# A change to a kernel

A Trainium2 kernel in raw Bass. Each change is traced through the code before it is run; then its result is given, and at the end why.

## The inputs

From the reference program:

~~~python
kernel_name = 'mk_gnn_preln_d4_gnn_r16_2e2a41'
~~~

The reference program's inputs, by name, type and shape:

~~~text
x: float32 [625, 768]
src: int32 [10000]
dst: int32 [10000]
edge_type_3: int32 [10000]
node_type_3: int32 [625]
L0_gnn_W1: float32 [768, 2048]
L0_gnn_a1_src: float32 [4, 512]
L0_gnn_a1_dst: float32 [4, 512]
L0_gnn_b1: float32 [2048]
L0_gnn_W2: float32 [2048, 768]
L0_gnn_a2_src: float32 [1, 768]
L0_gnn_a2_dst: float32 [1, 768]
L0_gnn_b2: float32 [768]
L1_gnn_W1: float32 [768, 2048]
L1_gnn_att_src1: float32 [4, 512]
L1_gnn_att_dst1: float32 [4, 512]
L1_gnn_b1: float32 [2048]
L1_gnn_W2: float32 [2048, 768]
L1_gnn_att_src2: float32 [1, 768]
L1_gnn_att_dst2: float32 [1, 768]
L1_gnn_b2: float32 [768]
L2_gnn_node_emb: float32 [3, 128]
L2_gnn_w_rel1: float32 [3, 896, 896]
L2_gnn_w_root1: float32 [896, 896]
L2_gnn_b1: float32 [896]
L2_gnn_w_rel2: float32 [3, 896, 768]
L2_gnn_w_root2: float32 [896, 768]
L2_gnn_b2: float32 [768]
L2_gnn_w_rel3: float32 [3, 768, 768]
L2_gnn_w_root3: float32 [768, 768]
L2_gnn_b3: float32 [768]
L3_gnn_W1: float32 [768, 768]
L3_gnn_a_src1: float32 [8, 96]
L3_gnn_a_dst1: float32 [8, 96]
L3_gnn_b1: float32 [768]
L3_gnn_W2: float32 [768, 768]
L3_gnn_a_src2: float32 [1, 768]
L3_gnn_a_dst2: float32 [1, 768]
L3_gnn_b2: float32 [768]
~~~

## The kernel

This version passes the check below. Parts that the changes do not touch are left out, as marked.

~~~python
import numpy as np
import concourse.bass as bass
from concourse import mybir
from contextlib import ExitStack
F32, F32R, F16, BF16 = mybir.dt.float32, mybir.dt.float32r, mybir.dt.float16, mybir.dt.bfloat16
U16, I32 = mybir.dt.uint16, mybir.dt.int32
ALU, ACT, AX = mybir.AluOpType, mybir.ActivationFunctionType, mybir.AxisListType
N, D, E, R, TD = 625, 768, 10000, 3, 128
NT = 5
P = N // NT
NP = 628
HC = NP // 2
ET = E // P
BANK = 512
SLOTS = 4
STAGES, PAIRS = 3, 5
AHEAD = PAIRS - 1
WMAX = 384
SLOPE, EPS, ABSENT, FLOOR = 0.2, 1e-5, -1e37, -1e30
PASSES = ((0, 0), (0, 1), (1, 0))
GAT_HEADS = {0: (4, 512), 1: (4, 512), 3: (8, 96)}
RGCN_IN = {1: 7, 2: 7, 3: 6}
RGCN_CHUNKS = {1: ((0, 384), (384, 256), (640, 256)), 2: ((0, 384), (384, 384)), 3: ((0, 384), (384, 384))}
SCRATCH = 512
class Signals:
    def __init__(self, sems, known):
        self.sems, self.known, self.counts, self.seen = sems, known, dict.fromkeys(sems, 0), {}
    def up(self, name, *key, by=1):
        self.counts[name] += by
        self.seen[key] = (name, self.counts[name])
        return self.sems[name], by
    def same(self, key, *other):
        self.seen[other] = self.seen[key]
    def at(self, *key):
        name, value = self.known.get(key, (next(iter(self.sems)), 1))
        return self.sems[name], value
def groups(w):
    return ((0, 4, 256), (4, 1, 256)) if w <= 256 else ((0, 2, BANK), (2, 2, BANK), (4, 1, BANK))
# ... lines 39 to 101 left out
                        yield ("norm_T", 3, d - 1)
    yield ("norm_T", 3, NT - 1)
def steps():
    for d in range(NT):
        yield ("load_x", d)
        if d:
            yield ("norm_T", 0, d - 1)
    yield ("norm_T", 0, NT - 1)
    for d in range(NT):
        yield ("count", d)
    yield from gat_steps(0)
    yield from gat_steps(1)
    yield from rgcn_steps()
    yield ("graph_again",)
    yield from gat_steps(3)
# ... lines 117 to 142 left out
def build(nc, I, out, known):
    ctx = ExitStack()
    with ctx:
        STEPS = list(steps())
        tiles_of = weight_tiles(I)
# ... lines 148 to 150 left out
            W += tiles_of.get(s, [])
        wend = {s: first_tile[s] + len(tiles_of.get(s, [])) for s in STEPS}
        names = ["psum_filled", "psum_free_dve", "psum_free_act", "weights_used", "weights_hi", "weights_lo",
                 "hi_ready", "lo_ready", "rows_used", "onehot_used", "norm_stats", "norm_rows", "norm_scale", "input_hi",
                 "input_lo", "scores_step", "score_rows", "exp_ready", "prob_step", "prob_ready", "prob_read",
                 "att_hi", "att_lo", "elu_step", "elu_relu", "elu_exp", "x2_hi", "x2_lo", "dve_step", "onehot",
                 "count_step", "graph", "pool_const", "pool_step", "x_added", "embed", "embed_hi", "mean_step"]
        dmas = ([f"weight_in{i}" for i in range(STAGES)] + [f"x_in{i}" for i in range(2)]
                + [f"x_out{i}" for i in range(2)] + [f"att_vec{i}" for i in range(2)]
                + ["edges_in", "bias_in", "bias2_in", "small_in", "counts_out0", "counts_out1", "counts_in", "graph_out0",
                   "graph_out1", "graph_in"])
        sems = {n: ctx.enter_context(nc.semaphore(n)) for n in names + dmas}
        G = Signals(sems, known)
        up, at = G.up, G.at
        base = -(-nc.sbuf_base // 32) * 32
        def sb(name, shape, dt, off):
            off = -(-off // 32) * 32
            return nc.alloc_sbuf_tensor_at(name, shape, dt, offset=base + off)
        tile_b = 2 * NP * 4
        XB = sb("XB", [128, 7, 2, NP], F32R, 0)
        o1 = 7 * tile_b
        XA = sb("XA", [128, 9, 2, NP], F32R, o1)
        og = o1 + 9 * tile_b
        def sg(name, shape, dt, size):
            nonlocal og
            t = sb(name, shape, dt, og)
            og += -(-size // 32) * 32
            return t
        Hg = sg("Hg", [P, NT, 2, 1024], F32R, NT * 2 * 1024 * 4)
        AT = sg("AT", [P, NT, 2, NP], F32R, NT * 2 * NP * 4)
        oprob = og
        prob = sg("prob", [P, NT, NP], F32, NT * NP * 4)
        Cg = sg("Cg", [P, NT, NP], U16, NT * NP * 2)
# ... lines 184 to 200 left out
        MT = sb("MT", [P, R, NT, 2, NP], F32R, ol); ol += R * NT * 2 * NP * 4
# ... lines 202 to 205 left out
        oc = o1
        def sc(name, shape, dt, size):
            nonlocal oc
            t = sb(name, shape, dt, oc)
            oc += -(-size // 32) * 32
            return t
        CW = R * N + 1
        iota32 = sc("iota32", [P, CW], I32, CW * 4)
        iota16 = sc("iota16", [P, CW], F16, CW * 2)
        srcs = sc("srcs", [P, 3, CW], F16, 3 * CW * 2)
        dsts = sc("dsts", [P, 3, 128], F16, 3 * 256)
        cr = sc("cr", [P, 2, CW], U16, 2 * CW * 2)
        cn = sc("cn", [P, 2, NP], U16, 2 * NP * 2)
        edge32 = sc("edge32", [P, 3, ET], I32, 3 * ET * 4)
        edgef = sc("edgef", [P, 3, ET], F32, 3 * ET * 4)
        cnt = sc("cnt", [P, NT, R], F32, 60)
        cnt1 = sc("cnt1", [P, NT, R], F32, 60)
        got = sc("got", [P, NT, R], F32, 60)
        oa = -(-max(og, ol) // 32) * 32
        def sa(name, shape, dt, size):
            nonlocal oa
            t = sb(name, shape, dt, oa)
            oa += -(-size // 32) * 32
            return t
# ... lines 230 to 239 left out
        ident = sa("ident", [128, 128], F32, 512)
# ... lines 241 to 256 left out
        x_scr = nc.dram_tensor("x_scratch", [3, N, D], F32).ap()
        cr_scr = nc.dram_tensor("relation_counts", [N, CW], U16).ap()
        cn_scr = nc.dram_tensor("edge_counts", [N, NP], U16).ap()
        ps = ctx.enter_context(nc.psum_tensor("ps", [128, SLOTS * 2 * BANK], F32))
        fill_of, seq, user = {}, [0], {}
        def slot(q):
            s0 = q % SLOTS * 2 * BANK
            return ps[:, s0:s0 + 2 * BANK]
        def halves(q, rows, n=HC):
            return slot(q).rearrange("p (c n) -> p c n", c=2)[:rows, :, :n]
        def h2(ap):
            return ap.rearrange("p (c n) -> p c n", c=2)
        def source(s):
            if s[0] == "project":
                return [(XB, k, 128) for k in range(6)]
            if s[0] == "project2":
                if s[1] == 3:
                    return [(XA, k, 96) for k in range(8)]
                return [(XA, k, 128) if k < 9 else (XB, k - 9, 128) for k in range(16)]
            return [((XB if s[1] == 2 else XA), k, 128) for k in range(RGCN_IN[s[1]])]
        def source_ready(s, k):
            if s[0] == "project":
                return ("input lo", s[1], NT - 1)
            if s[0] == "project2":
                return ("x2 lo", s[1], k) if s[1] == 3 else ("x2 lo", s[1], k // 4, k % 4)
            if s[1] == 1:
                return ("embed lo",) if k == 6 else ("input lo", 2, NT - 1)
            c = next(c for c, (f0, w) in enumerate(RGCN_CHUNKS[s[1] - 1]) if f0 <= 128 * k < f0 + w)
            return ("stage lo", s[1] - 1, c, k - RGCN_CHUNKS[s[1] - 1][c][0] // 128)
        def row_dest(s, s0, n, part, w):
            if s[0] == "project":
                c0 = s[2] * w % 1024
                return Hg[:, s0:s0 + n, part, c0:c0 + w]
            if s[0] == "project2":
                return Hg[:, s0:s0 + n, part, s[2] * w:s[2] * w + w]
            return Hl[:, s0:s0 + n, s[3], part, :w]
        def psum_rows(q, n, pitch, w):
            return slot(q)[:P, :n * pitch].rearrange("p (n c) -> p n c", n=n)[:, :, :w]
        gat_projects = [s for s in STEPS if s[0] in ("project", "project2")]
        loads_x = [s for s in STEPS if s[0] in ("load_x", "output", "combine_rows")]
        def pieces(s):
            if s[0] == "project" and s[1] == 3:
                return [(4 * s[2] + i, 96 * i, 96) for i in range(4)]
            return [(s[2] if s[0] == "project2" else s[2] % 2, 0, s[3])]
        def last_piece(s):
            _, l, h = s
            heads = GAT_HEADS[l][0]
            if h == heads:
                return ("project2", l, 2, 256)
            return ("project", l, 2 * h + 1, 256) if l < 3 else ("project", l, h // 4, 384)
# ... lines 307 to 321 left out
        def agg_key(l, h, f):
            return (l, h, f) if l < 3 else (l, h)
        def x2_place(l, h, f):
            if l == 3:
                return XA, h
            i = 4 * h + f
            return (XA, i) if i < 9 else (XB, i - 9)
        block = ctx.enter_context(nc.Block())
        @block.tensor
        def _(pe):
            mm = nc.tensor.matmul
            def acquire(*key):
                q = seq[0]
                seq[0] += 1
                fill_of[key] = q
                if q % SLOTS in user:
                    pe.wait_ge(*at("free", user[q % SLOTS]))
                user[q % SLOTS] = q
                return q
            pe.wait_ge(*at("ident",))
            for s in STEPS:
# ... lines 343 to 378 left out
                elif kind in ("attention_T", "mean_T"):
                    M = prob if kind == "attention_T" else mean
# ... lines 381 to 403 left out
                elif kind == "output":
# ... lines 405 to 408 left out
                    for c in range(2):
                        for t in range(NT):
                            for i, (a, b) in enumerate(PASSES):
                                last = mm(halves(q, P, 384)[:, c, :], AT[:, t, a, P * d:P * d + P],
                                          Hg[:, t, b, 384 * c:384 * c + 384],
                                          start=t == 0 and i == 0, stop=t == NT - 1 and i == 2)
                    last.then_inc(*up("psum_filled", "filled", *s))
                elif kind == "norm_T":
                    q = acquire(*s)
                    pe.wait_ge(*at("norm rows", *s[1:]))
                    for k in range(6):
                        c0 = k * P if k < 3 else BANK + (k - 3) * P
                        last = nc.tensor.transpose(slot(q)[:, c0:c0 + P], hn[:, 128 * k:128 * k + 128], ident[:P, :P])
                    last.then_inc(*up("psum_filled", "filled", *s))
                elif kind == "count":
                    seq[0] += seq[0] % 2
                    q = acquire(*s, 0)
                    acquire(*s, 1)
                    d = s[1]
                    o = ps[:P, q % SLOTS * 2 * BANK:q % SLOTS * 2 * BANK + 4 * BANK]
                    for t in range(ET):
                        n = d * ET + t
                        pe.wait_ge(*at("onehot", n))
                        for c in range(4):
                            c1 = min(BANK * c + BANK, R * N)
                            last = mm(o[:, BANK * c:c1], dsts[:, n % 3, :P], srcs[:, n % 3, BANK * c:c1],
                                      start=t == 0, stop=t == ET - 1)
                        if t == ET - 1:
                            last.then_inc(*up("psum_filled", "filled", *s))
                            G.same(("filled", *s), "onehot used", n)
                        else:
                            last.then_inc(*up("onehot_used", "onehot used", n))
                elif kind == "embed":
                    q = acquire(*s)
                    pe.wait_ge(*at("embed operands",))
                    for c in range(2):
                        for a in range(2):
                            last = mm(halves(q, TD)[:, c, :], emh[:, a, :], nth[:, HC * c:HC * c + HC],
                                      start=a == 0, stop=a == 1)
                    last.then_inc(*up("psum_filled", "filled", *s))
                elif kind == "combine":
                    _, i, c, f = s
# ... lines 451 to 502 left out
        def _(sp):
            loaded = [0]
            def load_weights(upto):
                while loaded[0] < min(upto, len(W)):
                    n = loaded[0]
                    ap, rows, w = W[n]
                    if n >= STAGES:
                        sp.wait_ge(*at("weights lo", n - STAGES))
                    sp.dma_start(stage[:rows, n % STAGES, :w], ap).then_inc(
                        *up(f"weight_in{n % STAGES}", "weights in", n, by=16))
                    loaded[0] += 1
            sp.dma_start(edge32[:, :, :], I["edges"]).then_inc(*up("edges_in", "edges in", by=16))
            for s in STEPS:
                if s[0] == "count":
                    d = s[1]
                    sp.wait_ge(*at("relation counts", d))
                    sp.dma_start(cr_scr[P * d:P * d + P, :R * N], cr[:, d % 2, :R * N]).then_inc(
                        *up(f"counts_out{d % 2}", "counts out", d, by=16))
                    sp.wait_ge(*at("edge counts", d))
                    sp.dma_start(cn_scr[P * d:P * d + P, :], cn[:, d % 2, :]).then_inc(
                        *up(f"graph_out{d % 2}", "graph out", d, by=16))
                load_weights(wend[s] + AHEAD + STAGES)
            for d in (NT - 2, NT - 1):
                sp.wait_ge(*at("graph out", d))
                sp.wait_ge(*at("counts out", d))
        @block.gpsimd
        def _(pool):
            split = [0]
            def split_lo(upto):
                while split[0] < min(upto, len(W)):
                    n = split[0]
                    _, rows, w = W[n]
                    pool.wait_ge(*at("weights hi", n))
                    nc.gpsimd.tensor_tensor(pairs[:rows, n % PAIRS, 1, :w], stage[:rows, n % STAGES, :w],
                                            pairs[:rows, n % PAIRS, 0, :w].bitcast(F32), ALU.subtract).then_inc(
                        *up("weights_lo", "weights lo", n))
                    split[0] += 1
            nc.gpsimd.memset(ident[:, :], 0.0).then_inc(*up("pool_const", "zeros"))
            pool.wait_ge(*at("zeros"))
            nc.gpsimd.affine_select(out=ident[:, :], in_=ident[:, :], compare_op=ALU.not_equal, fill=1.0, base=0,
                                    pattern=[[-1, 128]], channel_multiplier=1).then_inc(*up("pool_const", "ident"))
            nc.gpsimd.iota(iota32[:, :], pattern=[[1, CW]], base=0, channel_multiplier=0).then_inc(
                *up("pool_const", "iota"))
            nc.gpsimd.memset(mhalf[:, :], -0.5).then_inc(*up("pool_const", "mhalf"))
            pool.wait_ge(*at("mhalf"))
            def root(n):
                b = n % 2
                pool.wait_ge(*at("norm stats", n))
                nc.gpsimd.tensor_scalar(ve[:, b, :], mv[:, b, 1:2], EPS, 1.0, ALU.add, ALU.mult).then_inc(
                    *up("pool_step", "variance", n))
                pool.wait_ge(*at("variance", n))
                nc.gpsimd.tensor_tensor(rstd[:, b, :], ve[:, b, :], mhalf[:, :], ALU.pow).then_inc(
                    *up("norm_scale", "norm scale", n))
            for s in STEPS:
                if s in norm_of:
                    root(norm_order[norm_of[s]])
                elif s == ("embed",):
                    nc.gpsimd.iota(rii[:, :], pattern=[[0, 1]], base=0, channel_multiplier=1).then_inc(
                        *up("pool_step", "relation ids"))
                elif s in tiles_of:
                    split_lo(wend[s] + AHEAD)
        @block.scalar
        def _(act):
            A = nc.scalar.activation
            split = [0]
            def split_hi(upto):
                while split[0] < min(upto, len(W)):
                    n = split[0]
                    _, rows, w = W[n]
                    act.wait_ge(*at("weights in", n))
                    if n >= PAIRS:
                        act.wait_ge(*at("weights used", n - PAIRS))
                    A(pairs[:rows, n % PAIRS, 0, :w], stage[:rows, n % STAGES, :w], ACT.Copy).then_inc(
                        *up("weights_hi", "weights hi", n))
                    split[0] += 1
# ... lines 578 to 594 left out
            def load_vectors(i):
                s = gat_projects[i]
                if i >= 2:
                    act.wait_ge(*at("vectors read", i - 2))
                w = s[3]
                for v, name in enumerate(("a1", "a2")[s[0] == "project2"] + x for x in ("src", "dst")):
                    src = I[f"{name}_{s[1]}"][s[2] * w:s[2] * w + w]
                    act.dma_start(ab[:, i % 2, v, :w], src.partition_broadcast(P)).then_inc(
                        *up(f"att_vec{i % 2}", "vectors in", i, v, by=16))
            def store_x(i, ap, dst):
                act.dma_start(dst, ap).then_inc(*up(f"x_out{i % 2}", "x stored", i, by=16))
            def norm_rows(n, x_ap):
                b = n % 2
                act.wait_ge(*at("norm shift", n))
                if n:
                    act.wait_ge(*at("filled", "norm_T", *norm_list[n - 1]))
                act.wait_ge(*at("norm scale", n))
                A(hn[:, :], x_ap, ACT.Relu, bias=nb[:, b, :], scale=rstd[:, b, :]).then_inc(
                    *up("norm_rows", "norm rows", *norm_list[n]))
            def row_hi(s, w):
                for g, (s0, ns, pitch) in enumerate(groups(w)):
                    act.wait_ge(*at("filled", "rows", s, g))
                    A(row_dest(s, s0, ns, 0, w), psum_rows(fill_of["rows", s, g], ns, pitch, w), ACT.Copy).then_inc(
                        *up("hi_ready", "rows hi", s, g))
            def transposed_hi(s, j, dest, name):
                q = fill_of[(*s, j)]
                act.wait_ge(*at("filled", *s, j))
                for half, c0, n in ((0, 0, 3 * P), (1, 3 * P, 2 * P)):
                    A(dest[:, c0:c0 + n], slot(q)[:P, half * BANK:half * BANK + n], ACT.Copy).then_inc(
                        *up("att_hi", name + " hi", *s[1:], j, half))
            act.dma_start(b1t[:, :16], I["b1_0"]).then_inc(*up("bias_in", "b1 in", 0, by=16))
            load_x(0)
            for s in STEPS:
# ... lines 628 to 633 left out
                    if s[1] == NT - 1:
                        load_vectors(0)
                        load_vectors(1)
                elif kind == "norm_T":
                    l, d = s[1:]
                    X = XA if l == 2 else XB
                    act.wait_ge(*at("filled", *s))
                    A(X[:, 0:6, 0, P * d:P * d + P].rearrange("p (b k) c -> p b k c", b=2),
                      halves(fill_of[s], 128, 3 * P).rearrange("p b (k c) -> p b k c", k=3), ACT.Copy).then_inc(
                        *up("input_hi", "input hi", l, d))
                elif kind in ("project", "project2", "relation"):
                    split_hi(wend[s] + AHEAD)
                    if kind == "relation" and s[1:4] == (1, 0, 0):
                        act.wait_ge(*at("filled", "rows", ("project2", 1, 2, 256), 1))
                        act.wait_ge(*at("counts out", NT - 1))
                        act.wait_ge(*at("counts out", NT - 2))
                        act.dma_start(cr_in[:, :, :],
# ... lines 651 to 783 left out
        def _(dve):
            V = nc.vector
            last_tile = None
            junks = [0]
            def stats(n, x_ap):
                b = n % 2
                if n >= 2:
                    dve.wait_ge(*at("norm scale", n - 2))
                for i in range(2):
                    V.bn_stats(bns[:, b, i, :], x_ap[:, 384 * i:384 * i + 384]).then_inc(
                        *up("dve_step", "half stats", n, i))
                dve.wait_ge(*at("half stats", n, 1))
                V.bn_aggr(mv[:, b, :], bns[:, b, :, :].rearrange("p a c -> p (a c)")).then_inc(
                    *up("norm_stats", "norm stats", n))
            def shift(n):
                b = n % 2
                dve.wait_ge(*at("norm scale", n))
                if n >= 2:
                    dve.wait_ge(*at("norm rows", *norm_list[n - 2]))
                V.scalar_tensor_tensor(out=nb[:, b, :], in0=mv[:, b, 0:1], scalar=-1.0, in1=rstd[:, b, :],
                                       op0=ALU.mult, op1=ALU.mult).then_inc(*up("norm_stats", "norm shift", n))
            def minus_hi(out_ap, whole, hi_ap):
                return V.tensor_tensor(out_ap, whole, hi_ap.bitcast(F32), ALU.subtract)
            def finish_tile():
                nonlocal last_tile
                if last_tile is not None:
                    X, xi, m, b, hi, lo = last_tile
                    dve.wait_ge(*at(*hi))
                    minus_hi(X[:m, xi, 1, :], rl[:m, b, :], X[:m, xi, 0, :]).then_inc(*up("x2_lo", *lo))
                last_tile = None
            def transposed_lo(s, j, dest, name):
                q = fill_of[(*s, j)]
                for half, c0, n in ((0, 0, 3 * P), (1, 3 * P, 2 * P)):
                    dve.wait_ge(*at(name + " hi", *s[1:], j, half))
                    last = minus_hi(dest[:, 1, c0:c0 + n], slot(q)[:P, half * BANK:half * BANK + n],
                                    dest[:, 0, c0:c0 + n])
                last.then_inc(*up("att_lo", name + " lo", *s[1:], j))
                G.same((name + " lo", *s[1:], j), "free", q)
            def mask():
                for d in range(NT):
                    dve.wait_ge(*at("graph whole", d))
                    V.tensor_scalar(negm[:, d, :N], Cg[:, d, :N], 0.0, ABSENT, ALU.is_equal, ALU.mult).then_inc(
                        *up("graph", "mask", d))
            V.memset(cn[:, :, N:NP], 0).then_inc(*up("graph", "cn pad"))
            V.memset(AT[:, :, :, N:NP].bitcast(F32), 0.0).then_inc(*up("graph", "AT pad"))
            for s in STEPS:
                kind = s[0]
# ... lines 831 to 837 left out
                elif kind == "norm_T":
                    l, d = s[1:]
                    X = XA if l == 2 else XB
# ... lines 841 to 844 left out
                             X[:, 0:6, 0, c].rearrange("p (b k) c -> p b k c", b=2)).then_inc(
                        *up("input_lo", "input lo", l, d))
                    G.same(("input lo", l, d), "free", fill_of[s])
                elif kind == "count":
                    d = s[1]
                    if d == 0:
                        dve.wait_ge(*at("iota"))
                        V.tensor_copy(iota16[:, :], iota32[:, :]).then_inc(*up("count_step", "iota16"))
                        dve.wait_ge(*at("edges in"))
                        V.tensor_copy(edgef[:, :, :], edge32[:, :, :]).then_inc(*up("count_step", "edges float"))
                        dve.wait_ge(*at("edges float"))
                        V.scalar_tensor_tensor(out=edgef[:, 0, :], in0=edgef[:, 2, :], scalar=float(N),
                                               in1=edgef[:, 0, :], op0=ALU.mult, op1=ALU.add).then_inc(
                            *up("count_step", "edge keys"))
                        dve.wait_ge(*at("edge keys"))
                    for t in range(ET):
                        n = d * ET + t
                        if n >= 3:
                            dve.wait_ge(*at("onehot used", n - 3))
                        V.tensor_scalar(srcs[:, n % 3, :], iota16[:, :], edgef[:, 0, t:t + 1], None, ALU.is_equal)
                        V.tensor_scalar(dsts[:, n % 3, :P], iota16[:, P * d:P * d + P], edgef[:, 1, t:t + 1], None,
                                        ALU.is_equal).then_inc(*up("onehot", "onehot", n))
                    q = fill_of[(*s, 0)]
                    if d >= 2:
                        dve.wait_ge(*at("counts out", d - 2))
                        dve.wait_ge(*at("graph out", d - 2))
                    dve.wait_ge(*at("filled", *s))
                    V.tensor_copy(cr[:, d % 2, :R * N],
                                  ps[:P, q % SLOTS * 2 * BANK:q % SLOTS * 2 * BANK + R * N]).then_inc(
                        *up("count_step", "relation counts", d))
                    G.same(("relation counts", d), "free", q)
                    G.same(("relation counts", d), "free", q + 1)
                    dve.wait_ge(*at("relation counts", d))
                    V.tensor_reduce(cnt[:, d, :], cr[:, d % 2, :R * N].rearrange("p (r n) -> p r n", r=R), AX.X,
                                    ALU.add).then_inc(*up("count_step", "in-degrees", d))
                    V.tensor_tensor(cn[:, d % 2, :N], cr[:, d % 2, :N], cr[:, d % 2, N:2 * N], ALU.add).then_inc(
                        *up("count_step", "two relations", d))
                    dve.wait_ge(*at("two relations", d))
                    V.tensor_tensor(cn[:, d % 2, :N], cn[:, d % 2, :N], cr[:, d % 2, 2 * N:3 * N],
                                    ALU.add).then_inc(*up("count_step", "edge counts", d))
                    dve.wait_ge(*at("edge counts", d))
                    V.tensor_copy(Cg[:, d, :N], cn[:, d % 2, :N]).then_inc(*up("count_step", "graph copy", d))
                    dve.wait_ge(*at("graph copy", d))
                    dve.wait_ge(*at("ident"))
                    V.tensor_tensor(Cg[:, d, P * d:P * d + P], cn[:, d % 2, P * d:P * d + P], ident[:P, :P],
                                    ALU.add).then_inc(*up("count_step", "graph whole", d))
                    if d == NT - 1:
                        mask()
                        V.tensor_scalar(cnt1[:, :, :], cnt[:, :, :], 1.0, None, ALU.max).then_inc(
                            *up("count_step", "degree floor"))
                        V.tensor_scalar(got[:, :, :], cnt[:, :, :], 1.0, None, ALU.min)
                        dve.wait_ge(*at("degree floor"))
                        V.reciprocal(cnt1[:, :, :], cnt1[:, :, :]).then_inc(*up("count_step", "degree inverse"))
                        dve.wait_ge(*at("degree inverse"))
                        V.tensor_tensor(inv[:, :, :], cnt1[:, :, :], got[:, :, :], ALU.mult).then_inc(
                            *up("count_step", "inverse degrees"))
                elif kind in ("project", "project2", "relation"):
# ... lines 902 to 974 left out
                    V.tensor_tensor(z[:, :], mx[:, :], ad, ALU.add).then_inc(*up("scores_step", "top score", n))
# ... lines 976 to 1056 left out
                    V.tensor_copy(ntf[:, :], nti[:, :]).then_inc(*up("embed", "types float"))
                    V.memset(nth[:, N:NP].bitcast(F32), 0.0).then_inc(*up("embed", "types pad"))
                    dve.wait_ge(*at("relation ids"))
                    V.tensor_copy(rid[:, :], rii[:, :]).then_inc(*up("embed", "ids float"))
                    V.tensor_copy(emh[:, 0, :], emf[:, :]).then_inc(*up("embed", "emb hi"))
# ... lines 1062 to 1117 left out
                elif kind == "graph_again":
                    dve.wait_ge(*at("filled", "rows", ("combine_rows", 1), 2))
                    V.memset(AT[:, :, :, N:NP].bitcast(F32), 0.0).then_inc(*up("graph", "AT pad again"))
                    dve.wait_ge(*at("graph in"))
                    mask()
    return G.seen
def describe(nc, inputs):
    arrays = {}
    for name, a in inputs.items():
        arrays[name] = nc.dram_tensor(f"in_{name}", a.shape, mybir.dt.from_np(a.dtype), kind="ExternalInput").ap()
    return arrays, nc.dram_tensor("out_x", (N, D), F32, kind="ExternalOutput").ap()
def laid_out(k):
    c = np.ascontiguousarray
    edges = np.stack([k["src"], k["dst"], k["edge_type_3"]]).reshape(3, ET, P)
    out = {"x": c(k["x"]), "edges": c(edges.transpose(2, 0, 1)), "node_type": c(k["node_type_3"]),
           "emb": c(k["L2_gnn_node_emb"])}
    names = {0: ("a1_src", "a1_dst", "a2_src", "a2_dst"), 1: ("att_src1", "att_dst1", "att_src2", "att_dst2"),
             3: ("a_src1", "a_dst1", "a_src2", "a_dst2")}
    for l, (s1, d1, s2, d2) in names.items():
        g = f"L{l}_gnn_"
        rows = 128 if l < 3 else 96
        out[f"W1_{l}"], out[f"W2_{l}"] = c(k[g + "W1"]), c(k[g + "W2"])
        out[f"a1src_{l}"], out[f"a1dst_{l}"] = c(k[g + s1].reshape(-1)), c(k[g + d1].reshape(-1))
        out[f"a2src_{l}"], out[f"a2dst_{l}"] = c(k[g + s2].reshape(-1)), c(k[g + d2].reshape(-1))
        out[f"b1_{l}"] = c(k[g + "b1"].reshape(-1, rows).T)
        out[f"b2_{l}"] = c(k[g + "b2"])
    for i in (1, 2, 3):
        out[f"rel_{i}"], out[f"root_{i}"] = c(k[f"L2_gnn_w_rel{i}"]), c(k[f"L2_gnn_w_root{i}"])
    out["b1_2"] = c(np.concatenate([k["L2_gnn_b1"].reshape(-1, 128).T, k["L2_gnn_b2"].reshape(-1, 128).T], axis=1))
    out["b3_3"] = c(k["L2_gnn_b3"])
    return out
def kernel(**inputs):
    import concourse.bacc as bacc
    from concourse.bass_utils import run_bass_kernel_spmd
    arrays = laid_out({n: np.asarray(a) for n, a in inputs.items()})
    known = {}
    for _ in range(2):
        nc = bacc.Bacc("TRN2", target_bir_lowering=False, num_devices=1, dynamic_dma_scratch_size=SCRATCH)
        I, out = describe(nc, arrays)
        known = build(nc, I, out, known)
    r = run_bass_kernel_spmd(nc, [{f"in_{n}": a for n, a in arrays.items()}], core_ids=[0])
    return r.results[0]["out_x"]
~~~

## The check

Each version is built for the chip and then run in the instruction-level simulator with its race detector on. The run must end, and the outputs must be finite and agree with the reference within bounds. A version can fail by a data race, a semaphore race, a deadlock, NaN or inf, wrong values, a read of memory that it has not written, or a refusal by the build. The simulator fills memory that was never written with NaN and refuses most reads of bytes that still belong to an earlier tile.

## Change 1, to the kernel above

~~~diff
--- before.py
+++ after.py
@@ -11,6 +11,8 @@
 NP = 628
 HC = NP // 2
 ET = E // P
+EG = 4
+NG = ET // EG
 BANK = 512
 SLOTS = 4
 STAGES, PAIRS = 3, 5
@@ -102,6 +104,7 @@
                         yield ("norm_T", 3, d - 1)
     yield ("norm_T", 3, NT - 1)
 def steps():
+    yield ("bounds",)
     for d in range(NT):
         yield ("load_x", d)
         if d:
@@ -151,10 +154,11 @@
             W += tiles_of.get(s, [])
         wend = {s: first_tile[s] + len(tiles_of.get(s, [])) for s in STEPS}
         names = ["psum_filled", "psum_free_dve", "psum_free_act", "weights_used", "weights_hi", "weights_lo",
-                 "hi_ready", "lo_ready", "rows_used", "onehot_used", "norm_stats", "norm_rows", "norm_scale", "input_hi",
-                 "input_lo", "scores_step", "score_rows", "exp_ready", "prob_step", "prob_ready", "prob_read",
-                 "att_hi", "att_lo", "elu_step", "elu_relu", "elu_exp", "x2_hi", "x2_lo", "dve_step", "onehot",
-                 "count_step", "graph", "pool_const", "pool_step", "x_added", "embed", "embed_hi", "mean_step"]
+                 "hi_ready", "lo_ready", "rows_used", "norm_stats", "norm_rows", "norm_scale", "input_hi",
+                 "input_lo", "scores_step", "score_rows", "exp_ready", "prob_step", "prob_ready",
+                 "att_hi", "att_lo", "elu_step", "elu_relu", "elu_exp", "x2_hi", "x2_lo", "dve_step",
+                 "count_step", "bounds_step", "bounds", "bounds_rows", "count_rows", "edge_sums", "graph", "pool_const", "pool_step", "x_added", "embed", "embed_hi", "mean_step"]
+        names += [f"onehot{i}" for i in range(EG)] + [f"onehot_used{i}" for i in range(EG)]
         dmas = ([f"weight_in{i}" for i in range(STAGES)] + [f"x_in{i}" for i in range(2)]
                 + [f"x_out{i}" for i in range(2)] + [f"att_vec{i}" for i in range(2)]
                 + ["edges_in", "bias_in", "bias2_in", "small_in", "counts_out0", "counts_out1", "counts_in", "graph_out0",
@@ -212,10 +216,22 @@
         CW = R * N + 1
         iota32 = sc("iota32", [P, CW], I32, CW * 4)
         iota16 = sc("iota16", [P, CW], F16, CW * 2)
-        srcs = sc("srcs", [P, 3, CW], F16, 3 * CW * 2)
-        dsts = sc("dsts", [P, 3, 128], F16, 3 * 256)
+        srcs = sc("srcs", [P, EG, CW], F16, EG * CW * 2)
+        dsts = sc("dsts", [P, EG, 128], F16, EG * 256)
+        zero16 = sc("zero16", [1, BANK], F16, BANK * 2)
+        gdst32 = sc("gdst32", [NG, EG * P], I32, EG * P * 4)
+        gspan = sc("gspan", [NG, 2], F32, 8)
+        gid32 = sc("gid32", [NG, 1], I32, 4)
+        gid = sc("gid", [NG, 2], F32, 8)
+        first32 = sc("first32", [NG, NT], I32, 4 * NT)
+        first = sc("first", [NG, 2, NT], F32, 8 * NT)
+        touch = sc("touch", [NG, 3, NT], F32, 12 * NT)
+        reach = sc("reach", [1, 2, NT], F32, 8 * NT)
+        span = sc("span", [1, 4, NT + 1], F32, 16 * NT + 16)
+        bounds = sc("bounds", [1, 2, NT + 1], I32, 8 * NT + 8)
         cr = sc("cr", [P, 2, CW], U16, 2 * CW * 2)
         cn = sc("cn", [P, 2, NP], U16, 2 * NP * 2)
+        two = sc("two", [P, N], F32, N * 4)
         edge32 = sc("edge32", [P, 3, ET], I32, 3 * ET * 4)
         edgef = sc("edgef", [P, 3, ET], F32, 3 * ET * 4)
         cnt = sc("cnt", [P, NT, R], F32, 60)
@@ -420,24 +436,38 @@
                         c0 = k * P if k < 3 else BANK + (k - 3) * P
                         last = nc.tensor.transpose(slot(q)[:, c0:c0 + P], hn[:, 128 * k:128 * k + 128], ident[:P, :P])
                     last.then_inc(*up("psum_filled", "filled", *s))
+                elif kind == "bounds":
+                    q = acquire(*s)
+                    pe.wait_ge(*at("touched"))
+                    for side in range(2):
+                        for d in range(NT):
+                            c0 = side * BANK + NG * d
+                            last = nc.tensor.transpose(slot(q)[:1, c0:c0 + NG], touch[:, 1 + side, d:d + 1],
+                                                       ident[:NG, :NG])
+                    last.then_inc(*up("psum_filled", "filled", *s))
                 elif kind == "count":
-                    seq[0] += seq[0] % 2
+                    d = s[1]
+                    if d == 0:
+                        seq[0] += seq[0] % 2
+                        pe.wait_ge(*at("bounds"))
+                        passes = [pe.value_load(bounds[0:1, 0, i:i + 1], min_val=0, max_val=NT * NG)
+                                  for i in range(NT + 1)]
                     q = acquire(*s, 0)
                     acquire(*s, 1)
-                    d = s[1]
                     o = ps[:P, q % SLOTS * 2 * BANK:q % SLOTS * 2 * BANK + 4 * BANK]
-                    for t in range(ET):
-                        n = d * ET + t
-                        pe.wait_ge(*at("onehot", n))
-                        for c in range(4):
-                            c1 = min(BANK * c + BANK, R * N)
-                            last = mm(o[:, BANK * c:c1], dsts[:, n % 3, :P], srcs[:, n % 3, BANK * c:c1],
-                                      start=t == 0, stop=t == ET - 1)
-                        if t == ET - 1:
-                            last.then_inc(*up("psum_filled", "filled", *s))
-                            G.same(("filled", *s), "onehot used", n)
-                        else:
-                            last.then_inc(*up("onehot_used", "onehot used", n))
+                    for c in range(4):
+                        mm(o[:, BANK * c:BANK * c + BANK], zero16[:, :P], zero16[:, :], start=True, stop=True,
+                           skip_group_check=True)
+                    with pe.Fori(passes[d], passes[d + 1]) as g:
+                        for i in range(EG):
+                            pe.wait_ge(sems[f"onehot{i}"], g + 1)
+                            for c in range(4):
+                                c1 = min(BANK * c + BANK, R * N)
+                                last = mm(o[:, BANK * c:c1], dsts[:, i, :P], srcs[:, i, BANK * c:c1],
+                                          start=False, stop=True, skip_group_check=True)
+                            last.then_inc(sems[f"onehot_used{i}"], 1)
+                    mm(o[:, :2], zero16[:, :P], zero16[:, :2], start=False, stop=True,
+                       skip_group_check=True).then_inc(*up("psum_filled", "filled", *s))
                 elif kind == "embed":
                     q = acquire(*s)
                     pe.wait_ge(*at("embed operands",))
@@ -511,6 +541,7 @@
                     sp.dma_start(stage[:rows, n % STAGES, :w], ap).then_inc(
                         *up(f"weight_in{n % STAGES}", "weights in", n, by=16))
                     loaded[0] += 1
+            sp.dma_start(gdst32[:, :], I["dst"]).then_inc(*up("edges_in", "targets in", by=16))
             sp.dma_start(edge32[:, :, :], I["edges"]).then_inc(*up("edges_in", "edges in", by=16))
             for s in STEPS:
                 if s[0] == "count":
@@ -521,7 +552,7 @@
                     sp.wait_ge(*at("edge counts", d))
                     sp.dma_start(cn_scr[P * d:P * d + P, :], cn[:, d % 2, :]).then_inc(
                         *up(f"graph_out{d % 2}", "graph out", d, by=16))
-                load_weights(wend[s] + AHEAD + STAGES)
+                load_weights(wend[s] + AHEAD + STAGES if s in tiles_of else STAGES)
             for d in (NT - 2, NT - 1):
                 sp.wait_ge(*at("graph out", d))
                 sp.wait_ge(*at("counts out", d))
@@ -542,7 +573,10 @@
             nc.gpsimd.affine_select(out=ident[:, :], in_=ident[:, :], compare_op=ALU.not_equal, fill=1.0, base=0,
                                     pattern=[[-1, 128]], channel_multiplier=1).then_inc(*up("pool_const", "ident"))
             nc.gpsimd.iota(iota32[:, :], pattern=[[1, CW]], base=0, channel_multiplier=0).then_inc(
-                *up("pool_const", "iota"))
+                *up("pool_const", "iota32"))
+            nc.gpsimd.iota(gid32[:, :], pattern=[[0, 1]], base=0, channel_multiplier=1)
+            nc.gpsimd.iota(first32[:, :], pattern=[[P, NT]], base=0, channel_multiplier=0)
+            nc.gpsimd.memset(zero16[:, :], 0.0).then_inc(*up("pool_const", "iota"))
             nc.gpsimd.memset(mhalf[:, :], -0.5).then_inc(*up("pool_const", "mhalf"))
             pool.wait_ge(*at("mhalf"))
             def root(n):
@@ -559,6 +593,25 @@
                 elif s == ("embed",):
                     nc.gpsimd.iota(rii[:, :], pattern=[[0, 1]], base=0, channel_multiplier=1).then_inc(
                         *up("pool_step", "relation ids"))
+                elif s[0] == "count":
+                    d = s[1]
+                    b = d % 2
+                    T = nc.gpsimd.tensor_tensor
+                    pool.wait_ge(*at("relation counts", d))
+                    if d >= 2:
+                        pool.wait_ge(*at("graph out", d - 2))
+                    if d == 0:
+                        pool.wait_ge(*at("cn pad"))
+                    T(two[:, :], cr[:, b, :N], cr[:, b, N:2 * N], ALU.add).then_inc(
+                        *up("edge_sums", "two relations", d))
+                    pool.wait_ge(*at("two relations", d))
+                    T(cn[:, b, :N], two[:, :], cr[:, b, 2 * N:3 * N], ALU.add).then_inc(
+                        *up("edge_sums", "edge counts", d))
+                    pool.wait_ge(*at("edge counts", d))
+                    nc.gpsimd.tensor_copy(Cg[:, d, :N], cn[:, b, :N]).then_inc(*up("edge_sums", "graph copy", d))
+                    pool.wait_ge(*at("graph copy", d))
+                    T(Cg[:, d, P * d:P * d + P], cn[:, b, P * d:P * d + P], ident[:P, :P], ALU.add).then_inc(
+                        *up("edge_sums", "graph whole", d))
                 elif s in tiles_of:
                     split_lo(wend[s] + AHEAD)
         @block.scalar
@@ -634,6 +687,20 @@
                     if s[1] == NT - 1:
                         load_vectors(0)
                         load_vectors(1)
+                elif kind == "count":
+                    d = s[1]
+                    q = fill_of[(*s, 0)]
+                    act.wait_ge(*at("filled", *s))
+                    if d >= 2:
+                        act.wait_ge(*at("counts out", d - 2))
+                        act.wait_ge(*at("edge counts", d - 2))
+                    for r in range(R):
+                        c0 = q % SLOTS * 2 * BANK + N * r
+                        A(cr[:, d % 2, N * r:N * r + N], ps[:P, c0:c0 + N], ACT.Copy,
+                          accum_out=cnt[:, d, r:r + 1]).then_inc(*up("count_rows", "relation", d, r))
+                    G.same(("relation", d, R - 1), "relation counts", d)
+                    G.same(("relation", d, R - 1), "free", q)
+                    G.same(("relation", d, R - 1), "free", q + 1)
                 elif kind == "norm_T":
                     l, d = s[1:]
                     X = XA if l == 2 else XB
@@ -845,51 +912,74 @@
                              X[:, 0:6, 0, c].rearrange("p (b k) c -> p b k c", b=2)).then_inc(
                         *up("input_lo", "input lo", l, d))
                     G.same(("input lo", l, d), "free", fill_of[s])
+                elif kind == "bounds":
+                    n = iter(range(30))
+                    def step(instruction):
+                        key = ("bounds step", next(n))
+                        instruction.then_inc(*up("bounds_step", *key))
+                        dve.wait_ge(*at(*key))
+                    dve.wait_ge(*at("iota"))
+                    V.tensor_copy(iota16[:, :], iota32[:, :]).then_inc(*up("count_step", "iota16"))
+                    V.tensor_copy(gid[:, 0:1], gid32[:, :])
+                    step(V.tensor_copy(first[:, 0, :], first32[:, :]))
+                    V.tensor_scalar(gid[:, 1:2], gid[:, 0:1], 1.0, None, ALU.add)
+                    V.tensor_scalar(first[:, 1, :], first[:, 0, :], float(P), None, ALU.add)
+                    dve.wait_ge(*at("edges in"))
+                    V.tensor_reduce(gspan[:, 0:1], gdst32[:, :], AX.X, ALU.min)
+                    step(V.tensor_reduce(gspan[:, 1:2], gdst32[:, :], AX.X, ALU.max))
+                    step(V.tensor_scalar(touch[:, 0, :], first[:, 0, :], gspan[:, 1:2], None, ALU.is_le))
+                    step(V.scalar_tensor_tensor(out=touch[:, 0, :], in0=first[:, 1, :], scalar=gspan[:, 0:1],
+                                                in1=touch[:, 0, :], op0=ALU.is_gt, op1=ALU.mult))
+                    V.tensor_scalar(touch[:, 2, :], touch[:, 0, :], gid[:, 1:2], None, ALU.mult)
+                    step(V.tensor_scalar(touch[:, 1, :], touch[:, 0, :], gid[:, 0:1], None, ALU.mult))
+                    V.scalar_tensor_tensor(out=touch[:, 1, :], in0=touch[:, 0, :], scalar=float(NG),
+                                           in1=touch[:, 1, :], op0=ALU.mult, op1=ALU.subtract).then_inc(
+                        *up("count_step", "touched"))
+                    V.tensor_copy(edgef[:, :, :], edge32[:, :, :]).then_inc(*up("count_step", "edges float"))
+                    dve.wait_ge(*at("edges float"))
+                    V.scalar_tensor_tensor(out=edgef[:, 0, :], in0=edgef[:, 2, :], scalar=float(N),
+                                           in1=edgef[:, 0, :], op0=ALU.mult, op1=ALU.add).then_inc(
+                        *up("count_step", "edge keys"))
+                    dve.wait_ge(*at("filled", *s))
+                    step(V.tensor_reduce(reach[:, :, :],
+                                         slot(fill_of[s])[:1, :].rearrange("p (c n) -> p c n", c=2)[
+                                             :, :, :NT * NG].rearrange("p c (d g) -> p c d g", d=NT),
+                                         AX.X, ALU.max))
+                    step(V.tensor_scalar(span[:, 0, :NT], reach[:, 0, :], -1.0, float(NG), ALU.mult, ALU.add))
+                    step(V.tensor_scalar(span[:, 0, :NT], span[:, 0, :NT], float(NG - 1), None, ALU.min))
+                    step(V.scalar_tensor_tensor(out=span[:, 1, :NT], in0=span[:, 0, :NT], scalar=1.0,
+                                                in1=reach[:, 1, :], op0=ALU.add, op1=ALU.max))
+                    V.memset(span[:, 2, 0:1], 0.0)
+                    step(V.tensor_tensor(span[:, 1, :NT], span[:, 1, :NT], span[:, 0, :NT], ALU.subtract))
+                    for d in range(NT):
+                        step(V.tensor_tensor(span[:, 2, d + 1:d + 2], span[:, 2, d:d + 1], span[:, 1, d:d + 1],
+                                             ALU.add))
+                    V.tensor_copy(bounds[:, 0, :], span[:, 2, :])
+                    step(V.tensor_tensor(span[:, 3, :NT], span[:, 0, :NT], span[:, 2, :NT], ALU.subtract))
+                    V.tensor_copy(bounds[:, 1, :NT], span[:, 3, :NT]).then_inc(*up("bounds", "bounds"))
+                    G.same(("bounds",), "free", fill_of[s])
                 elif kind == "count":
                     d = s[1]
                     if d == 0:
-                        dve.wait_ge(*at("iota"))
-                        V.tensor_copy(iota16[:, :], iota32[:, :]).then_inc(*up("count_step", "iota16"))
-                        dve.wait_ge(*at("edges in"))
-                        V.tensor_copy(edgef[:, :, :], edge32[:, :, :]).then_inc(*up("count_step", "edges float"))
-                        dve.wait_ge(*at("edges float"))
-                        V.scalar_tensor_tensor(out=edgef[:, 0, :], in0=edgef[:, 2, :], scalar=float(N),
-                                               in1=edgef[:, 0, :], op0=ALU.mult, op1=ALU.add).then_inc(
-                            *up("count_step", "edge keys"))
+                        dve.wait_ge(*at("bounds"))
+                        passes = [dve.value_load(bounds[0:1, 0, i:i + 1], min_val=0, max_val=NT * NG)
+                                  for i in range(NT + 1)]
+                        shift_of = [dve.value_load(bounds[0:1, 1, i:i + 1], min_val=-NT * NG, max_val=NG - 1)
+                                    for i in range(NT)]
                         dve.wait_ge(*at("edge keys"))
-                    for t in range(ET):
-                        n = d * ET + t
-                        if n >= 3:
-                            dve.wait_ge(*at("onehot used", n - 3))
-                        V.tensor_scalar(srcs[:, n % 3, :], iota16[:, :], edgef[:, 0, t:t + 1], None, ALU.is_equal)
-                        V.tensor_scalar(dsts[:, n % 3, :P], iota16[:, P * d:P * d + P], edgef[:, 1, t:t + 1], None,
-                                        ALU.is_equal).then_inc(*up("onehot", "onehot", n))
-                    q = fill_of[(*s, 0)]
-                    if d >= 2:
-                        dve.wait_ge(*at("counts out", d - 2))
-                        dve.wait_ge(*at("graph out", d - 2))
-                    dve.wait_ge(*at("filled", *s))
-                    V.tensor_copy(cr[:, d % 2, :R * N],
-                                  ps[:P, q % SLOTS * 2 * BANK:q % SLOTS * 2 * BANK + R * N]).then_inc(
-                        *up("count_step", "relation counts", d))
-                    G.same(("relation counts", d), "free", q)
-                    G.same(("relation counts", d), "free", q + 1)
-                    dve.wait_ge(*at("relation counts", d))
-                    V.tensor_reduce(cnt[:, d, :], cr[:, d % 2, :R * N].rearrange("p (r n) -> p r n", r=R), AX.X,
-                                    ALU.add).then_inc(*up("count_step", "in-degrees", d))
-                    V.tensor_tensor(cn[:, d % 2, :N], cr[:, d % 2, :N], cr[:, d % 2, N:2 * N], ALU.add).then_inc(
-                        *up("count_step", "two relations", d))
-                    dve.wait_ge(*at("two relations", d))
-                    V.tensor_tensor(cn[:, d % 2, :N], cn[:, d % 2, :N], cr[:, d % 2, 2 * N:3 * N],
-                                    ALU.add).then_inc(*up("count_step", "edge counts", d))
-                    dve.wait_ge(*at("edge counts", d))
-                    V.tensor_copy(Cg[:, d, :N], cn[:, d % 2, :N]).then_inc(*up("count_step", "graph copy", d))
-                    dve.wait_ge(*at("graph copy", d))
-                    dve.wait_ge(*at("ident"))
-                    V.tensor_tensor(Cg[:, d, P * d:P * d + P], cn[:, d % 2, P * d:P * d + P], ident[:P, :P],
-                                    ALU.add).then_inc(*up("count_step", "graph whole", d))
+                    with dve.Fori(passes[d], passes[d + 1]) as g:
+                        group = nc.s_assert_within(g + shift_of[d], 0, NG - 1, skip_runtime_bounds_check_because=
+                                                   "a pass's group lies between its tile's first and last")
+                        for i in range(EG):
+                            dve.wait_ge(sems[f"onehot_used{i}"], g)
+                            V.tensor_scalar(srcs[:, i, :], iota16[:, :], edgef[:, 0, bass.ds(group * EG + i, 1)],
+                                            None, ALU.is_equal)
+                            V.tensor_scalar(dsts[:, i, :P], iota16[:, P * d:P * d + P],
+                                            edgef[:, 1, bass.ds(group * EG + i, 1)], None,
+                                            ALU.is_equal).then_inc(sems[f"onehot{i}"], 1)
                     if d == NT - 1:
                         mask()
+                        dve.wait_ge(*at("relation counts", d))
                         V.tensor_scalar(cnt1[:, :, :], cnt[:, :, :], 1.0, None, ALU.max).then_inc(
                             *up("count_step", "degree floor"))
                         V.tensor_scalar(got[:, :, :], cnt[:, :, :], 1.0, None, ALU.min)
@@ -1129,7 +1219,7 @@
 def laid_out(k):
     c = np.ascontiguousarray
     edges = np.stack([k["src"], k["dst"], k["edge_type_3"]]).reshape(3, ET, P)
-    out = {"x": c(k["x"]), "edges": c(edges.transpose(2, 0, 1)), "node_type": c(k["node_type_3"]),
+    out = {"x": c(k["x"]), "edges": c(edges.transpose(2, 0, 1)), "dst": c(k["dst"].reshape(NG, EG * P)), "node_type": c(k["node_type_3"]),
            "emb": c(k["L2_gnn_node_emb"])}
     names = {0: ("a1_src", "a1_dst", "a2_src", "a2_dst"), 1: ("att_src1", "att_dst1", "att_src2", "att_dst2"),
              3: ("a_src1", "a_dst1", "a_src2", "a_dst2")}
~~~

### Trace

**Step 1. Hunks in order.**
- Constants EG=4, NG=80/4=20.
- Step `("bounds",)` put first.
- Semaphores: `onehot`, `onehot_used`, `prob_read` removed; `onehot0..3`, `onehot_used0..3`, `bounds_step`, `bounds`, `count_rows`, `edge_sums` and others added.
- SBUF `sc` region: `srcs`/`dsts` grow from 3 to 4 buffers; `zero16`, `gdst32`, `gspan`, `gid32`, `gid`, `first32`, `first`, `touch`, `reach`, `span`, `bounds`, `two` added ahead of `edge32`, `edgef`, `cnt`, `cnt1`, `got`.
- PE: `bounds` transposes; the count becomes a zero fill, a register loop and a closing zero matmul.
- SP: extra DMA on `edges_in`; weight loads capped at STAGES off tile steps.
- Pool: new iotas, `zero16`; edge sums moved from VectorE.
- ScalarE: PSUM count evacuation with `accum_out=cnt`.
- VectorE: bounds arithmetic, register loop, degree inverse kept.
- Host: `dst` as [20,500].

**Step 2. PSUM slots.** `bounds` takes q=0, five `norm_T` take 1..5, so `seq[0]` is 6 at count 0 and stays 6. The counts take (6,7), (8,9), up to (14,15): slots 2,3 then 0,1, aligned pairs. q=6 waits for free 2, q=9 for free 5; q=4 waits for free 0, given by `G.same(("bounds",), "free", fill_of[s])`. Closed.

**Step 3. Bounds arithmetic.** For touched groups, `touch[:,1]` = 20−gid and `touch[:,2]` = gid+1. The maxima give 20−first and last+1. For first=3, last=7: span0=3, span1=8−3=5, shift=3−cumulative. An untouched tile gives first 19 and length 1, so trips are at least one. The last trip has group=last. The transposes fill columns 0..99 of each half, matching the `(d g)` view. `bounds[:,1,5]` is never loaded. Sixteen `step` calls fit `range(30)`; dependent operations are separated by waits. Closed.

**Step 4. One-hot semaphores.** At pass g VectorE waits `onehot_used{i}` >= g, then raises `onehot{i}` to g+1; PE waits for g+1. At g=0 the wait is 0; at g=1 it needs PE's first use; the last of at most 100 passes behaves alike. Each semaphore has one incrementing engine. The `srcs` write has no increment, but the following `dsts` write on the strict-FIFO VectorE queue does. Closed.

**Step 5. Accumulation.** Four zero matmuls with `start=True` cover four banks and set the bits of all 512 columns each, so `start=False` adds. `zero16` is written by Pool before "iota" (value 4), VectorE waits for that before "bounds", and PE waits for "bounds". The closing matmul adds zero to two columns and, since matmuls complete in order per the Trainium skill's TensorE page, covers all. Closed.

**Step 6. `edges_in`.** Two DMAs share it; "edges in" is 32, reachable only when both are complete, and nobody waits for 16. Closed.

**Step 7. Deadlock by moved work.** Pool at count waits for ScalarE, which waits for PE. Could SP block on "weights lo" before its count DMA? `else STAGES` allows only n=0..2 there, which have no wait. At a tile step SP needs "weights lo" up to wend+3, which `split_lo(wend[s] + AHEAD)` supplies. Closed.

**Step 8. Moved reads of `cr`, `cn`.** ScalarE waits "counts out" d−2 and "edge counts" d−2, covering SP and Pool readers. Pool waits "graph out" d−2 and "cn pad". Pool's reads of `cn` for "graph whole" d−2 precede increments awaited in d−1. `mask()` waits "graph whole" for each d. Closed.

**Step 9. Where does the `sc` region end?** `oc = o1`, and XA occupies 9 × 5024 = 45216 bytes before Hg begins. In padded bytes: iota32 7520, iota16 3776 (11296); srcs 15008 (26304); dsts 1024, zero16 1024 (28352); gdst32 2016 (30368); gspan, gid32, gid, first32 128 (30496); first, touch, reach 192 (30688); span 96, bounds 64 (30848); cr 7520 (38368); cn 2528 (40896); two 2528 (43424); edge32 960 (44384); edgef 960 (45344); cnt, cnt1, got 64 each (45536).

The total passes XA by 320 bytes. Before the change it was 7520+3776+11264+768+7520+2528+1920+192 = 35488, wholly inside XA. So `cnt` now lies at Hg bytes 128..191, `cnt1` at 192..255 and `got` at 256..319: Hg[:, 0, 0, 32:80]. The tail of `edgef` holds types only, consumed by "edge keys".

**Step 10. Is the overlap ordered?** `row_hi` has ScalarE write `Hg[:, s0:s0+n, 0, c0:c0+w]`; for project index 0 with w=256 that is tiles 0..3, columns 0..255, over all three arrays. ScalarE waits there for `"filled", "rows"`. VectorE, after the last loop, runs `mask()`, waits "relation counts" 4, then reads `cnt`, writes `cnt1` and `got`, takes the reciprocal and multiplies into `inv`.

Does the first project wait for that? Its input is ("input lo", 0, 4), earlier on VectorE. Weights need Pool's `split_lo`, which follows Pool's count 4, not VectorE's degree work. Slots 0..3 were freed by ("relation", d, 2), which is ScalarE. "graph whole" 4 lets Pool and VectorE go on in parallel. Nothing printed makes ScalarE wait for "degree floor", "degree inverse" or "inverse degrees".

VectorE's later `rows` low-part work follows the degree work, but ScalarE's high part comes first, since the low part subtracts it. Parts of the project code are left out, so an unseen wait is not ruled out.

**Step 11. Remaining places.** `accum_out` is F32, and the Trainium skill says accumulator output adds fp32 results and works from PSUM. ScalarE reading across banks is allowed. Pool touches only SBUF. Register use in `Fori` is not decided by the Trainium skill. Whether the left-out lines use `prob_read` is not shown.

**Step 12. Forecast.** The printed lines put `cnt`, `cnt1` and `got` inside Hg, and ScalarE's first project rows are unordered with VectorE's degree work. Depending on timing, `inv` or Hg could be spoiled; a race detector should meet the missing order first. Wrong values is the second possibility.

Verdict before the run: it fails with a data race (chance of passing: 10 in 100).

### Result

The version was refused by the build.

~~~text
AssertionError: tensor_tensor on nc.gpsimd: add with in0 dt.uint16, in1 dt.uint16 and out dt.float32 has no Pool-engine datapath: with a floating-point out the Pool engine runs only pow, or add, subtract and mult on floating-point inputs (neuron-cc: NCC_IBIR766 "the Pool engine only supports pow/add/subtract/mult for float TensorTensor", or NCC_IXCG966 / NCC_IXCG083 when in0 is a 32- or 64-bit integer); use nc.vector.tensor_tensor
  line 1247, in kernel: known = build(nc, I, out, known)
  line 559, in build: @block.gpsimd
  line 605, in _: T(two[:, :], cr[:, b, :N], cr[:, b, N:2 * N], ALU.add).then_inc(
~~~

## Trying a fix

The message names the first sum that the change moved to Pool: `T(two[:, :], cr[:, b, :N], cr[:, b, N:2 * N], ALU.add)`. `cr` is U16 and `two` is F32, and the message refuses this Pool add of two U16 inputs with a floating-point out. The next sum mixes F32 `two` with U16 `cr`, and the last mixes U16 `cn` with F32 `ident`. A repair that keeps the work on Pool must convert with `tensor_copy` and add only F32. Widening `cr` would disturb its U16 DMA. The conversion needs two F32 rows. Step 9 already puts `cnt`, `cnt1` and `got` inside Hg, which step 10 finds unordered, so `sc` must start one tile earlier, in XB's seventh tile, which `norm_T` never writes.

~~~diff
--- before.py
+++ after.py
@@ -208,5 +208,5 @@
         mean = sb("mean", [P, NT, N], F32, NT * R * N * 2)
         b3b = sb("b3b", [P, D], F32, 6 * tile_b)
-        oc = o1
+        oc = o1 - tile_b
         def sc(name, shape, dt, size):
             nonlocal oc
@@ -232,5 +232,5 @@
         cr = sc("cr", [P, 2, CW], U16, 2 * CW * 2)
         cn = sc("cn", [P, 2, NP], U16, 2 * NP * 2)
-        two = sc("two", [P, N], F32, N * 4)
+        parts = sc("parts", [P, 2, N], F32, 2 * N * 4)
         edge32 = sc("edge32", [P, 3, ET], I32, 3 * ET * 4)
         edgef = sc("edgef", [P, 3, ET], F32, 3 * ET * 4)
@@ -603,14 +603,25 @@
                     if d == 0:
                         pool.wait_ge(*at("cn pad"))
-                    T(two[:, :], cr[:, b, :N], cr[:, b, N:2 * N], ALU.add).then_inc(
+                    C = nc.gpsimd.tensor_copy
+                    C(parts[:, :, :], cr[:, b, :2 * N].rearrange("p (r n) -> p r n", r=2)).then_inc(
+                        *up("edge_sums", "relation floats", d))
+                    pool.wait_ge(*at("relation floats", d))
+                    T(parts[:, 0, :], parts[:, 0, :], parts[:, 1, :], ALU.add).then_inc(
                         *up("edge_sums", "two relations", d))
                     pool.wait_ge(*at("two relations", d))
-                    T(cn[:, b, :N], two[:, :], cr[:, b, 2 * N:3 * N], ALU.add).then_inc(
-                        *up("edge_sums", "edge counts", d))
+                    C(parts[:, 1, :], cr[:, b, 2 * N:3 * N]).then_inc(*up("edge_sums", "third relation", d))
+                    pool.wait_ge(*at("third relation", d))
+                    T(parts[:, 0, :], parts[:, 0, :], parts[:, 1, :], ALU.add).then_inc(
+                        *up("edge_sums", "float counts", d))
+                    pool.wait_ge(*at("float counts", d))
+                    C(cn[:, b, :N], parts[:, 0, :]).then_inc(*up("edge_sums", "edge counts", d))
                     pool.wait_ge(*at("edge counts", d))
                     nc.gpsimd.tensor_copy(Cg[:, d, :N], cn[:, b, :N]).then_inc(*up("edge_sums", "graph copy", d))
                     pool.wait_ge(*at("graph copy", d))
-                    T(Cg[:, d, P * d:P * d + P], cn[:, b, P * d:P * d + P], ident[:P, :P], ALU.add).then_inc(
-                        *up("edge_sums", "graph whole", d))
+                    T(parts[:, 1, :P], parts[:, 0, P * d:P * d + P], ident[:P, :P], ALU.add).then_inc(
+                        *up("edge_sums", "self edges", d))
+                    pool.wait_ge(*at("self edges", d))
+                    C(Cg[:, d, P * d:P * d + P], parts[:, 1, :P]).then_inc(*up("edge_sums", "graph whole", d))
+                    pool.wait_ge(*at("graph whole", d))
                 elif s in tiles_of:
                     split_lo(wend[s] + AHEAD)
~~~

Every Pool add now has F32 inputs and output, and each dependent step waits for the one before. The counts are small integers, exact in F32. The `sc` total becomes 45536 + 2496 = 48032 bytes, ending at 43008 of XA's 45216, clear of Hg. New risks are left-out writers of XB's seventh tile, casts by Pool's `tensor_copy`, and faults in the register loops that the refusal hid. The last weighs most. Chance of passing: 57 in 100.

The patched version passed the check.

The pass confirms that the build accepts the F32 adds and the casts, and that the check finds no fault with `sc` begun in XB; the patched version was not run on a chip. The patch cures the fault for the check and keeps the sums on Pool, at the price of more Pool instructions and waits. The final wait for "graph whole" and the moved start were not tested alone.

Two uses of "must" go too far. For "must convert with `tensor_copy` and add only F32", the message limits a floating-point out, so an all-U16 sum stays untried. For "`sc` must start one tile earlier", 48032 − 45216 = 2816 bytes would do. Whether left-out lines write XB's seventh tile early was not shown.

## Why change 1 failed

The deciding rule comes from the build's message: whether the Pool engine has a datapath for an add depends on the dtypes of both inputs and the output together. The integer sources and the float intermediate broke it.

Before change 1 the same sums were VectorE instructions. The two that add up the relations, the first of them `V.tensor_tensor(cn[:, d % 2, :N], cr[...], cr[...], ALU.add)`, had uint16 in and out; the one into `Cg` added uint16 `cn` and F32 `ident`. The rule is one for the Pool engine, so it did not bear on them.

On a chip. The build refuses this version, so no program exists and nothing reaches a chip.

The trace in hindsight. No step checked the dtypes of the moved sums. Step 8 traced only their waits, and step 11 said of this engine only "Pool touches only SBUF", which tests the memory and assumes that the operand types are legal. The Pool `tensor_tensor` calls that were there before change 1, in `split_lo` and `root`, had passed the build; the declarations of their operands are left out.

The byte counts of step 9 hold on recount. The race inferred in step 10 was not run, since the build stopped first. The patched version does not have that overlap, because its region starts one tile earlier and ends inside XA, so its pass does not show whether the race was real. Step 12 ranked the race first without asking whether the build accepts each instruction.

To carry over. When an elementwise instruction moves from VectorE to the Pool engine, check the dtypes of both inputs and the output against what that engine accepts, not only the memory and the waits. Here an add of two uint16 inputs into a float32 output was refused.
